# A change to a kernel

A Trainium2 kernel in Tile for eight cores. Each change is traced through the code before it is run; then its result is given, and at the end why.

## The inputs

From the reference program:

~~~python
kernel_name = 'mk_adj_ffn_d2_adj_r2_99be3e'
~~~

The reference program's inputs, by name, type and shape, before any split over the cores:

~~~text
x: bfloat16 [32, 256, 128]
adj: bfloat16 [256, 256]
L0_gnn_bias_in: bfloat16 [256, 128]
L0_gnn_bias_out: bfloat16 [256, 128]
L0_gnn_gate_w_in: bfloat16 [128, 1]
L0_gnn_gate_b_in: bfloat16 [256, 1]
L0_gnn_gate_w_out: bfloat16 [128, 1]
L0_gnn_gate_b_out: bfloat16 [256, 1]
L0_gnn_loop_gate: bfloat16 [128, 1]
L0_ffn_W1: bfloat16 [128, 512]
L0_ffn_b1: bfloat16 [512]
L0_ffn_Wg: bfloat16 [512, 8]
L0_ffn_bg: bfloat16 [8]
L0_ffn_Wd: bfloat16 [8, 512, 128]
L0_ffn_bd: bfloat16 [8, 128]
L1_gnn_Wg0: bfloat16 [128, 128]
L1_gnn_bg0: bfloat16 [128]
L1_gnn_Wg1: bfloat16 [128, 128]
L1_gnn_bg1: bfloat16 [128]
L1_gnn_Wih: bfloat16 [4, 512, 128]
L1_gnn_Whh: bfloat16 [4, 512, 128]
L1_gnn_bih: bfloat16 [4, 512]
L1_gnn_bhh: bfloat16 [4, 512]
L1_ffn_router_w: bfloat16 [8, 128]
L1_ffn_w1: bfloat16 [8, 341, 128]
L1_ffn_w2: bfloat16 [8, 128, 341]
L1_ffn_w3: bfloat16 [8, 341, 128]
~~~

## The kernel

This version passes the check below.

~~~python
import concourse.bass as bass
import concourse.tile as tile
from concourse import mybir
from concourse.masks import make_identity
BF = mybir.dt.bfloat16
F32 = mybir.dt.float32
AF = mybir.ActivationFunctionType
OP = mybir.AluOpType
AX = mybir.AxisListType
NB = 4
BUFS = {"Ym": 2, "sg": 2, "tg": 2, "cn": 2, "v": 2, "tcn": 2, "ht": 2, "xg": 3, "sa": 3, "hm": 3, "a1": 2, "a2": 2}
GROUPS = ((0, 1), (2, 3))
def input_shard_spec():
    return {"x": (("core_a", "core_b", "hbm"), None, None)}
def kernel(tc, ins, outs):
    nc = tc.nc
    x, adj, out = ins["x"], ins["adj"], outs[0]
    from contextlib import ExitStack
    with ExitStack() as es:
        cp = es.enter_context(tc.tile_pool(name="const", bufs=1))
        wks = [es.enter_context(tc.tile_pool(name="work%d" % g, bufs=2)) for g in range(2)]
        sms = [es.enter_context(tc.tile_pool(name="small%d" % g, bufs=2)) for g in range(2)]
        cur = [0]
        class _P:
            def __init__(self, pools):
                self.pools = pools
            def tile(self, shape, dt, name, tag):
                tag = tag or name
                g = cur[0]
                return self.pools[g].tile(
                    shape, dt, name="%s_g%d" % (name, g), tag=tag, bufs=BUFS.get(tag, 1))
        wk, sm = _P(wks), _P(sms)
        pps = [es.enter_context(tc.tile_pool(name="ps%d" % g, bufs=2, space=bass.MemoryType.PSUM)) for g in range(2)]
        pbig = es.enter_context(tc.tile_pool(name="psb", bufs=4, space=bass.MemoryType.PSUM))
        nc.scalar.preload_act_table_set("gelu_and_others")
        def ps(shape, dt=F32):
            return pps[cur[0]].tile(shape, dt, name="ps_g%d" % cur[0], tag="ps")
        def pb(shape, dt=F32):
            return pbig.tile(shape, dt, name="psb_t", tag="psb")
        idf = cp.tile([128, 128], F32, name="idf")
        make_identity(nc, idf[:])
        idb = cp.tile([128, 128], BF, name="idb")
        nc.vector.tensor_copy(idb[:], idf[:])
        mhalf = cp.tile([128, 4], F32, name="mhalf")
        nc.gpsimd.memset(mhalf[:], -0.5)
        gb3 = cp.tile([128, 2, 3], BF, name="gb3")
        nc.gpsimd.memset(gb3[:], 0.0)
        zero = cp.tile([64, 128], BF, name="zero")
        nc.gpsimd.memset(zero[:], 0.0)
        desc = cp.tile([128, 4, 8], F32, name="desc")
        nc.gpsimd.iota(
            desc[:], pattern=[[0, 4], [-1, 8]], base=8, channel_multiplier=0, allow_small_or_imprecise_dtypes=True
        )
        ones_c = cp.tile([128, 1], BF, name="ones_c")
        nc.gpsimd.memset(ones_c[:], 1.0)
        ind = cp.tile([8, 4], BF, name="ind")
        nc.gpsimd.memset(ind[:], 0.0)
        for o in (0, 4):
            nc.gpsimd.affine_select(
                out=ind[:], in_=ind[:], compare_op=OP.not_equal, fill=0.5, base=-o,
                pattern=[[-1, 4]], channel_multiplier=1,
            )
        nc.gpsimd.tensor_scalar(out=ind[:, 2:3], in0=ind[:, 2:3], scalar1=2.0, scalar2=None, op0=OP.mult)
        xs = cp.tile([128, NB, 2, 128], BF, name="xs")
        for g in range(2):
            nc.sync.dma_start(
                out=xs[:, 2 * g : 2 * g + 2], in_=x[2 * g : 2 * g + 2].rearrange("b (p t) d -> p b t d", t=2)
            )
        adjN = cp.tile([128, 2, 256], BF, name="adjN")
        nc.scalar.dma_start(out=adjN[:], in_=adj.rearrange("(t p) s -> p t s", p=128))
        gw3t = cp.tile([128, 3], BF, name="gw3t")
        for j, nm in enumerate(("L0_gnn_gate_w_in", "L0_gnn_gate_w_out", "L0_gnn_loop_gate")):
            nc.scalar.dma_start(out=gw3t[:, j : j + 1], in_=ins[nm][:, :])
        gw3 = gw3t[:]
        for j, nm in enumerate(("L0_gnn_gate_b_in", "L0_gnn_gate_b_out")):
            nc.sync.dma_start(out=gb3[:, :, j], in_=ins[nm].rearrange("(p t) o -> p (t o)", t=2))
        bin_ = cp.tile([128, 2, 128], BF, name="bin_")
        bout = cp.tile([128, 2, 128], BF, name="bout")
        nc.sync.dma_start(out=bin_[:], in_=ins["L0_gnn_bias_in"].rearrange("(p t) d -> p t d", t=2))
        nc.sync.dma_start(out=bout[:], in_=ins["L0_gnn_bias_out"].rearrange("(p t) d -> p t d", t=2))
        rows = cp.tile([16, 128], BF, name="rows")
        nc.sync.dma_start(out=rows[0:4, :], in_=ins["L0_ffn_b1"].rearrange("(g h) -> g h", h=128))
        nc.sync.dma_start(out=rows[4:12, :], in_=ins["L1_ffn_router_w"][:, :])
        W1 = cp.tile([128, 512], BF, name="W1")
        nc.sync.dma_start(out=W1[:], in_=ins["L0_ffn_W1"][:, :])
        Wg = cp.tile([128, 4, 8], BF, name="Wg")
        nc.sync.dma_start(out=Wg[:], in_=ins["L0_ffn_Wg"].rearrange("(k p) e -> p k e", p=128))
        bgB = cp.tile([128, 8], BF, name="bgB")
        nc.sync.dma_start(out=bgB[:], in_=ins["L0_ffn_bg"][:].partition_broadcast(128))
        WihT = cp.tile([128, 4, 4, 128], BF, name="WihT")
        WhhT = cp.tile([128, 4, 4, 128], BF, name="WhhT")
        nc.sync.dma_start_transpose(
            out=WihT[:].rearrange("d p g h -> d (p g h)"), in_=ins["L1_gnn_Wih"].rearrange("p j h -> (p j) h"))
        nc.sync.dma_start_transpose(
            out=WhhT[:, 1:4].rearrange("d p g h -> d (p g h)"),
            in_=ins["L1_gnn_Whh"][1:4].rearrange("p j h -> (p j) h"))
        Wd = cp.tile([128, 4, 8, 128], BF, name="Wd")
        for k in range(4):
            nc.sync.dma_start(
                out=Wd[:, k], in_=ins["L0_ffn_Wd"][:, k * 128 : (k + 1) * 128, :].rearrange("e p c -> p e c")
            )
        bdr = cp.tile([8, 128], BF, name="bdr")
        nc.sync.dma_start(out=bdr[:], in_=ins["L0_ffn_bd"][:, :])
        bg0r = cp.tile([1, 128], BF, name="bg0r")
        nc.sync.dma_start(out=bg0r[:], in_=ins["L1_gnn_bg0"].rearrange("(o h) -> o h", o=1))
        bg1B = cp.tile([128, 128], BF, name="bg1B")
        nc.sync.dma_start(out=bg1B[:], in_=ins["L1_gnn_bg1"][:].partition_broadcast(128))
        G0 = cp.tile([128, 128], BF, name="G0")
        G1 = cp.tile([128, 128], BF, name="G1")
        nc.sync.dma_start(out=G0[:], in_=ins["L1_gnn_Wg0"][:, :])
        nc.sync.dma_start(out=G1[:], in_=ins["L1_gnn_Wg1"][:, :])
        brow = cp.tile([8, 4, 128], BF, name="brow")
        nc.sync.dma_start(out=brow[0:4], in_=ins["L1_gnn_bih"].rearrange("p (g h) -> g p h", h=128))
        nc.sync.dma_start(out=brow[4:8], in_=ins["L1_gnn_bhh"].rearrange("p (g h) -> g p h", h=128))
        w1T = cp.tile([128, 2728], BF, name="w1T")
        w3T = cp.tile([128, 2728], BF, name="w3T")
        wtl = cp.tile([128, 2, 16], BF, name="wtl")
        w2T = cp.tile([128, 3, 1024], BF, name="w2T")
        w2f = ins["L1_ffn_w2"].rearrange("e c h -> (e c) h")
        HOFF = (0, 128, 213)
        for j, (t, nm) in enumerate(((w1T, "L1_ffn_w1"), (w3T, "L1_ffn_w3"))):
            f = ins[nm].rearrange("e h c -> (e h) c")
            nc.sync.dma_start_transpose(out=t[:, 0:2720], in_=f[0:2720, :])
            nc.sync.dma_start_transpose(out=wtl[:, j], in_=f[2712:2728, :])
        for k in range(3):
            nc.sync.dma_start_transpose(out=w2T[:, k], in_=w2f[:, HOFF[k] : HOFF[k] + 128])
        for j, t in enumerate((w1T, w3T)):
            nc.sync.dma_start(out=t[:, 2720:2728], in_=wtl[:, j, 8:16])
        nc.sync.dma_start(
            out=w2T[0:43, 2].rearrange("p (a b) -> p a b", b=128),
            in_=zero[0:43].unsqueeze(1).broadcast_to([43, 8, 128]))
        adjT = cp.tile([128, 2, 256], BF, name="adjT")
        atp = pb([128, 2, 256], BF)
        for mt in range(2):
            for tt in range(2):
                nc.tensor.transpose(atp[:, mt, tt * 128 : (tt + 1) * 128], adjN[:, tt, mt::2], idb[:])
        nc.scalar.copy(adjT[:], atp[:])
        rps = pb([128, 16], BF)
        nc.tensor.transpose(rps[:, 0:12], rows[0:12, :], idb[0:12, 0:12])
        colf = cp.tile([128, 16], F32, name="colf")
        nc.scalar.copy(colf[:, 0:12], rps[:, 0:12])
        b1c = colf[:, 0:4]
        rwT = colf[:, 4:12]
        rsp = pb([1, 256])
        for m in range(2):
            nc.tensor.matmul(rsp[:], lhsT=ones_c[:], rhs=adjT[:, m], start=m == 0, stop=m == 1)
        rsum = cp.tile([1, 2, 256], BF, name="rsum")
        for b in range(2):
            nc.scalar.copy(rsum[:, b], rsp[:])
        x1 = cp.tile([128, NB, 2, 128], F32, name="x1")
        x2 = cp.tile([128, NB, 2, 128], F32, name="x2")
        x3 = cp.tile([128, NB, 2, 128], F32, name="x3")
        def layernorm(src, tag, dt=BF):
            st = sm.tile([128, 4, 6], F32, name="st", tag="st")
            mv = sm.tile([128, 4, 2], F32, name="mv", tag="mv")
            for i in range(4):
                nc.vector.bn_stats(st[:, i], src[:, i])
                nc.vector.bn_aggr(mv[:, i], st[:, i])
            ve = sm.tile([128, 4], F32, name="ve", tag="ve")
            nc.gpsimd.tensor_scalar(out=ve[:], in0=mv[:, :, 1], scalar1=1e-5, scalar2=None, op0=OP.add)
            rs = sm.tile([128, 4], F32, name="rs", tag="rs")
            nc.gpsimd.tensor_tensor(out=rs[:], in0=ve[:], in1=mhalf[:], op=OP.pow)
            xn = wk.tile([128, 4, 128], dt, name="xn" + tag, tag="xn" + tag)
            for i in range(4):
                nc.vector.tensor_scalar(
                    out=xn[:, i], in0=src[:, i], scalar1=mv[:, i, 0:1], scalar2=rs[:, i : i + 1],
                    op0=OP.subtract, op1=OP.mult,
                )
            return xn
        def transpose4(src, tag):
            tp = ps([128, 4, 128], BF)
            for i in range(4):
                nc.tensor.transpose(tp[:, i], src[:, i], idb[:])
            t = wk.tile([128, 4, 128], BF, name="T" + tag, tag="T" + tag)
            nc.vector.tensor_copy(t[:], tp[:])
            return t
        def bc(ap, n):
            return ap.unsqueeze(2).broadcast_to([128, 4, n])
        def first_hot(L, m, tag):
            w = sm.tile([128, 4, 8], F32, name="w" + tag, tag="w" + tag)
            nc.vector.tensor_tensor(out=w[:], in0=L[:], in1=bc(m[:], 8), op=OP.is_equal)
            nc.vector.tensor_tensor(out=w[:], in0=w[:], in1=desc[:], op=OP.mult)
            wm = sm.tile([128, 4], F32, name="wm" + tag, tag="wm" + tag)
            nc.vector.tensor_reduce(out=wm[:], in_=w[:], axis=AX.X, op=OP.max)
            nc.vector.tensor_tensor(out=w[:], in0=w[:], in1=bc(wm[:], 8), op=OP.is_equal)
            return w
        def exps(L, m, tag):
            d = sm.tile([128, 4, 8], F32, name="d" + tag, tag="d" + tag)
            nc.vector.tensor_tensor(out=d[:], in0=L[:], in1=bc(m[:], 8), op=OP.subtract)
            t = sm.tile([128, 4, 8], F32, name="t" + tag, tag="t" + tag)
            nc.scalar.activation(t[:], d[:], AF.Tanh, scale=0.5)
            den = sm.tile([128, 4, 8], F32, name="de" + tag, tag="de" + tag)
            nc.vector.tensor_scalar(out=den[:], in0=t[:], scalar1=-1.0, scalar2=1.0, op0=OP.mult, op1=OP.add)
            nc.vector.reciprocal(den[:], den[:])
            nc.vector.scalar_tensor_tensor(
                out=t[:], in0=t[:], scalar=1.0, in1=den[:], op0=OP.add, op1=OP.mult
            )
            z = sm.tile([128, 4], F32, name="z" + tag, tag="z" + tag)
            nc.vector.reduce_sum(z[:], t[:], axis=AX.X)
            return t, z
        st = [dict() for _ in GROUPS]
        def tok(t, g):
            return t[:, 2 * g : 2 * g + 2].rearrange("p b t d -> p (b t) d")
        def gnn0(g):
            cur[0] = g
            src = tok(xs, g)
            xn = layernorm(src, "a")
            xnT = transpose4(xn, "a")
            gl = ps([128, 4, 3])
            for i in range(4):
                nc.tensor.matmul(gl[:, i], lhsT=xnT[:, i], rhs=gw3, start=True, stop=True)
            s = sm.tile([128, 4, 3], F32, name="s", tag="s")
            nc.vector.tensor_tensor(
                out=s[:].rearrange("p (b t) k -> p b t k", b=2),
                in0=gl[:].rearrange("p (b t) k -> p b t k", b=2),
                in1=gb3[:].unsqueeze(1).broadcast_to([128, 2, 2, 3]), op=OP.add,
            )
            nc.scalar.activation(s[:], s[:], AF.Tanh, scale=0.5)
            nc.vector.tensor_scalar(out=s[:], in0=s[:], scalar1=0.5, scalar2=0.5, op0=OP.mult, op1=OP.add)
            s12 = sm.tile([128, 4], F32, name="s12", tag="s12")
            nc.vector.tensor_tensor(out=s12[:], in0=s[:, :, 0], in1=s[:, :, 1], op=OP.add)
            mp = [pb([128, 2, 128]) for _ in range(2)]
            xnv = xn[:].rearrange("p (b t) d -> p b t d", b=2)
            for nt in range(2):
                for m in range(2):
                    nc.tensor.matmul(
                        mp[nt][:], lhsT=adjT[:, m, nt::2], rhs=xnv[:, :, m],
                        start=m == 0, stop=m == 1,
                    )
            pr = wk.tile([128, 4, 4, 128], BF, name="pr", tag="pr")
            acc = ps([128, 4, 128])
            for i in range(4):
                b, nt = divmod(i, 2)
                nc.vector.tensor_scalar(out=pr[:, i, 0], in0=xn[:, i], scalar1=s[:, i, 2:3], scalar2=None, op0=OP.mult)
                nc.scalar.activation(pr[:, i, 3], mp[nt][:, b], AF.Copy, scale=s12[:, i : i + 1])
                nc.scalar.activation(pr[:, i, 1], bin_[:, nt], AF.Copy, scale=s[:, i, 0:1])
                nc.vector.tensor_scalar(out=pr[:, i, 2], in0=bout[:, nt], scalar1=s[:, i, 1:2], scalar2=None, op0=OP.mult)
                for j in range(4):
                    nc.tensor.matmul(acc[:, i], lhsT=idb[:], rhs=pr[:, i, j], start=j == 0, stop=j == 3)
            nc.vector.scalar_tensor_tensor(
                out=tok(x1, g), in0=acc[:], scalar=0.0, in1=src, op0=OP.max, op1=OP.add)
        def ffn0(g):
            cur[0] = g
            xn = layernorm(tok(x1, g), "b")
            xT = transpose4(xn, "b")
            HT = wk.tile([128, 4, 512], BF, name="HT", tag="HT")
            for k in range(4):
                hp = pb([128, 512])
                nc.tensor.matmul(hp[:], lhsT=W1[:, k * 128 : (k + 1) * 128],
                                 rhs=xT[:].rearrange("p a b -> p (a b)"), start=True, stop=True)
                nc.scalar.activation(HT[:, k], hp[:], AF.Gelu, bias=b1c[:, k : k + 1])
            lp = ps([128, 4, 8])
            for i in range(4):
                for k in range(4):
                    nc.tensor.matmul(lp[:, i], lhsT=HT[:, k, i * 128 : (i + 1) * 128], rhs=Wg[:, k],
                                     start=k == 0, stop=k == 3)
            L = sm.tile([128, 4, 8], F32, name="L0", tag="L0")
            nc.vector.tensor_tensor(out=L[:], in0=lp[:], in1=bgB[:].unsqueeze(1).broadcast_to([128, 4, 8]), op=OP.add)
            m = sm.tile([128, 4], F32, name="m0", tag="m0")
            nc.vector.reduce_max(m[:], L[:], axis=AX.X)
            _, z = exps(L, m, "0")
            nc.vector.reciprocal(z[:], z[:])
            w = first_hot(L, m, "0")
            gt = sm.tile([128, 4, 8], F32, name="gt0", tag="gt0")
            nc.vector.tensor_tensor(out=gt[:], in0=w[:], in1=bc(z[:], 8), op=OP.mult)
            gtT = ps([8, 4, 128])
            for i in range(4):
                nc.tensor.transpose(gtT[:, i], gt[:, i], idf[:])
            gTs = wk.tile([8, 4, 128], BF, name="gTs", tag="gTs")
            nc.scalar.copy(gTs[:], gtT[:])
            accp = ps([128, 4, 128])
            for i in range(4):
                Ym = wk.tile([128, 8, 128], BF, name="Ym", tag="Ym")
                for half in range(2):
                    yp = pb([128, 4, 128])
                    for k in range(4):
                        nc.tensor.matmul(yp[:], lhsT=HT[:, k, i * 128 : (i + 1) * 128],
                                         rhs=Wd[:, k, half * 4 : half * 4 + 4], start=k == 0, stop=k == 3)
                    if half == 0:
                        nc.vector.tensor_tensor(
                            out=Ym[:, 0:4], in0=yp[:],
                            in1=gt[:, i, 0:4].unsqueeze(2).broadcast_to([128, 4, 128]), op=OP.mult)
                    else:
                        for e in range(4):
                            nc.scalar.activation(Ym[:, 4 + e], yp[:, e], AF.Copy, scale=gt[:, i, 4 + e : 5 + e])
                nc.tensor.matmul(accp[:, i], lhsT=gTs[:, i], rhs=bdr[:], start=True, stop=False, skip_group_check=True)
                for e in range(8):
                    nc.tensor.matmul(accp[:, i], lhsT=idb[:], rhs=Ym[:, e], start=False, stop=e == 7,
                                     skip_group_check=True)
            nc.vector.tensor_tensor(out=tok(x2, g), in0=accp[:], in1=tok(x1, g), op=OP.add)
        def gcn(g):
            cur[0] = g
            xn = layernorm(tok(x2, g), "c")
            zp = ps([128, 2, 256])
            for b in range(2):
                for m in range(2):
                    nc.tensor.matmul(zp[:, b], lhsT=xn[:, b * 2 + m], rhs=adjT[:, m], start=m == 0, stop=m == 1)
            zT = wk.tile([128, 512], BF, name="zT", tag="zT")
            nc.vector.tensor_copy(zT[:], zp[:].rearrange("p a b -> p (a b)"))
            hp = ps([128, 512])
            nc.tensor.matmul(hp[:], lhsT=G0[:], rhs=zT[:], start=True, stop=False)
            nc.tensor.matmul(hp[:], lhsT=bg0r[:], rhs=rsum[:].rearrange("p a b -> p (a b)"), start=False, stop=True)
            h1 = wk.tile([128, 512], BF, name="h1", tag="h1")
            nc.scalar.activation(h1[:], hp[:], AF.Relu)
            h1v = h1[:].rearrange("p (b t) -> p b t", b=2)
            up = ps([128, 4, 128])
            for i in range(4):
                nc.tensor.matmul(up[:, i], lhsT=h1v[:, i // 2, i % 2 :: 2], rhs=G1[:], start=True, stop=True)
            u = wk.tile([128, 4, 128], BF, name="u", tag="u")
            nc.vector.tensor_tensor(out=u[:], in0=up[:], in1=bg1B[:].unsqueeze(1).broadcast_to([128, 4, 128]), op=OP.add)
            h2p = ps([128, 2, 256])
            for b in range(2):
                for m in range(2):
                    nc.tensor.matmul(h2p[:, b], lhsT=u[:, b * 2 + m], rhs=adjT[:, m], start=m == 0, stop=m == 1)
            hh = wk.tile([128, 2, 256], BF, name="hh", tag="hh")
            nc.scalar.activation(hh[:], h2p[:], AF.Relu)
            st[g]["h"] = hh
        def halve_weights():
            for t, p0 in ((WihT, 0), (WhhT, 1)):
                nc.vector.tensor_scalar(out=t[:, p0:, 0:2], in0=t[:, p0:, 0:2], scalar1=0.5, scalar2=None, op0=OP.mult)
                nc.vector.tensor_scalar(out=t[:, p0:, 3], in0=t[:, p0:, 3], scalar1=0.5, scalar2=None, op0=OP.mult)
        def half_up(t):
            nc.vector.tensor_scalar(out=t, in0=t, scalar1=0.5, scalar2=0.5, op0=OP.mult, op1=OP.add)
        def lstm(g):
            cur[0] = g
            hin = st[g]["h"]
            h2 = cp.tile([128, 2, 256], BF, name="h2_%d" % g)
            for p in range(1, 5):
                nw = 256 // p
                n = 2 * nw
                C = None
                hs = None
                for s in range(p):
                    src = (hin if p == 1 else h2)[:, :, s : s + (nw - 1) * p + 1 : p]
                    fl = s > 0
                    sg = wk.tile([128, 4, 2, nw], BF, name="sg", tag="sg")
                    if p == 1:
                        banks = ((0,), (2,), (3,))
                    elif p == 4:
                        banks = ((0, 1, 2, 3),)
                    else:
                        banks = ((0, 1), (2, 3)) if fl else ((0,), (2, 3))
                    for gates in banks:
                        g0, ng = gates[0], len(gates)
                        zp = ps([128, ng, 2, nw])
                        nc.tensor.matmul(
                            zp[:].rearrange("p g b w -> p g (b w)"), lhsT=brow[:, p - 1],
                            rhs=ind[:, g0 : g0 + ng].unsqueeze(2).broadcast_to([8, ng, n]),
                            start=True, stop=False, skip_group_check=True)
                        for j, gate in enumerate(gates):
                            nc.tensor.matmul(zp[:, j], lhsT=WihT[:, p - 1, gate], rhs=src, start=False, stop=not fl,
                                             skip_group_check=True)
                        if fl:
                            for j, gate in enumerate(gates):
                                nc.tensor.matmul(zp[:, j], lhsT=WhhT[:, p - 1, gate], rhs=hs, start=False, stop=True,
                                                 skip_group_check=True)
                        nc.scalar.activation(sg[:, g0 : g0 + ng], zp[:], AF.Tanh)
                    half_up(sg[:, 0:2] if fl else sg[:, 0])
                    cn = wk.tile([128, 2, nw], BF, name="cn", tag="cn")
                    if fl:
                        v = wk.tile([128, 2, nw], BF, name="v", tag="v")
                        nc.vector.tensor_tensor(out=v[:], in0=sg[:, 1], in1=C[:], op=OP.mult)
                    nc.vector.tensor_tensor(out=cn[:], in0=sg[:, 0], in1=sg[:, 2], op=OP.mult)
                    if fl:
                        nc.vector.tensor_tensor(out=cn[:], in0=v[:], in1=cn[:], op=OP.add)
                    C = cn
                    tcn = wk.tile([128, 2, nw], BF, name="tcn", tag="tcn")
                    nc.scalar.activation(tcn[:], C[:], AF.Tanh)
                    half_up(sg[:, 3])
                    if s == p - 1:
                        dst = h2[:, :, p - 1 : p - 1 + (nw - 1) * p + 1 : p]
                    else:
                        ht = wk.tile([128, 2, nw], BF, name="ht", tag="ht")
                        dst = ht[:]
                        hs = dst
                    nc.vector.tensor_tensor(out=dst, in0=sg[:, 3], in1=tcn[:], op=OP.mult)
            hT = ps([128, 4, 128], BF)
            for i in range(4):
                nc.tensor.transpose(hT[:, i], h2[:, i // 2, i % 2 :: 2], idb[:])
            nc.vector.tensor_tensor(out=tok(x3, g), in0=hT[:], in1=tok(x2, g), op=OP.add)
        osb = cp.tile([128, NB, 2, 128], BF, name="osb")
        def router(g):
            cur[0] = g
            xn = layernorm(tok(x3, g), "d", F32)
            tp = ps([128, 4, 128])
            for i in range(4):
                nc.tensor.transpose(tp[:, i], xn[:, i], idf[:])
            xT32 = wk.tile([128, 4, 128], F32, name="xT32", tag="xT32")
            nc.vector.tensor_copy(xT32[:], tp[:])
            xT = wk.tile([128, 512], BF, name="xTm", tag="xTm")
            nc.scalar.copy(xT[:], tp[:].rearrange("p a b -> p (a b)"))
            lp = ps([128, 4, 8])
            for i in range(4):
                nc.tensor.matmul(lp[:, i], lhsT=xT32[:, i], rhs=rwT, start=True, stop=True)
            L = sm.tile([128, 4, 8], F32, name="L1", tag="L1")
            nc.vector.tensor_copy(L[:], lp[:])
            m = sm.tile([128, 4], F32, name="m1", tag="m1")
            nc.vector.reduce_max(m[:], L[:], axis=AX.X)
            E, z = exps(L, m, "1")
            o1 = first_hot(L, m, "1")
            L2 = sm.tile([128, 4, 8], F32, name="L2", tag="L2")
            nc.vector.scalar_tensor_tensor(out=L2[:], in0=o1[:], scalar=-3.0e38, in1=L[:], op0=OP.mult, op1=OP.add)
            m2 = sm.tile([128, 4], F32, name="m2", tag="m2")
            nc.vector.reduce_max(m2[:], L2[:], axis=AX.X)
            o2 = first_hot(L2, m2, "2")
            nc.vector.tensor_tensor(out=o2[:], in0=o2[:], in1=E[:], op=OP.mult)
            e2 = sm.tile([128, 4], F32, name="e2", tag="e2")
            nc.vector.reduce_sum(e2[:], o2[:], axis=AX.X)
            nc.vector.scalar_tensor_tensor(out=z[:], in0=z[:], scalar=1e-9, in1=e2[:], op0=OP.mult, op1=OP.add)
            nc.vector.tensor_scalar(out=z[:], in0=z[:], scalar1=1.0, scalar2=None, op0=OP.add)
            nc.vector.reciprocal(z[:], z[:])
            gt = sm.tile([128, 4, 8], F32, name="gt1", tag="gt1")
            nc.vector.tensor_tensor(out=gt[:], in0=o1[:], in1=o2[:], op=OP.add)
            nc.vector.tensor_tensor(out=gt[:], in0=gt[:], in1=bc(z[:], 8), op=OP.mult)
            gtT = ps([8, 4, 128])
            for i in range(4):
                nc.tensor.transpose(gtT[:, i], gt[:, i], idf[:])
            gTs = wk.tile([8, 512], BF, name="gTm", tag="gTm")
            nc.scalar.copy(gTs[:], gtT[:].rearrange("p a b -> p (a b)"))
            gB = wk.tile([128, 8, 512], BF, name="gB", tag="gB")
            for e in range(8):
                nc.sync.dma_start(out=gB[:, e], in_=gTs[e : e + 1, :].unsqueeze(1).broadcast_to([1, 128, 512]))
            st[g]["xT"], st[g]["gB"] = xT, gB
        def moe(g):
            cur[0] = g
            xT, gB = st[g]["xT"], st[g]["gB"]
            acc = ps([128, 512])
            steps = [(e, k) for e in range(8) for k in range(3)]
            p1s, hms, xgs = {}, {}, {}
            def issue_p1(j):
                e, k = steps[j]
                p1 = pb([128, 512])
                o = e * 341 + HOFF[k]
                nc.tensor.matmul(p1[:], lhsT=w1T[:, o : o + 128], rhs=xT[:], start=True, stop=True)
                a = wk.tile([128, 512], BF, name="sa", tag="sa")
                nc.scalar.activation(a[:], p1[:], AF.Silu)
                p1s[j] = a
            def issue_w2(j):
                e, k = steps[j]
                nc.tensor.matmul(acc[:], lhsT=w2T[:, k, e * 128 : (e + 1) * 128], rhs=hms[j][:],
                                 start=j == 0, stop=j == len(steps) - 1, skip_group_check=True)
            def issue_xg(e):
                xg = wk.tile([128, 512], BF, name="xg", tag="xg")
                eng = nc.vector if e % 2 == 0 else nc.gpsimd
                eng.tensor_tensor(out=xg[:], in0=gB[:, e], in1=xT[:], op=OP.mult)
                xgs[e] = xg
            issue_p1(0)
            issue_xg(0)
            issue_xg(1)
            for j, (e, k) in enumerate(steps):
                if j + 1 < len(steps):
                    issue_p1(j + 1)
                p3 = pb([128, 512])
                o = e * 341 + HOFF[k]
                nc.tensor.matmul(p3[:], lhsT=w3T[:, o : o + 128], rhs=xgs[e][:], start=True, stop=True)
                hm = wk.tile([128, 512], BF, name="hm", tag="hm")
                nc.vector.tensor_tensor(out=hm[:], in0=p3[:], in1=p1s[j][:], op=OP.mult)
                hms[j] = hm
                if k == 2 and e + 2 < 8:
                    issue_xg(e + 2)
                if j > 0:
                    issue_w2(j - 1)
            issue_w2(len(steps) - 1)
            yT = wk.tile([128, 512], F32, name="yT", tag="yT")
            nc.scalar.copy(yT[:], acc[:])
            yp = ps([128, 4, 128])
            for i in range(4):
                nc.tensor.transpose(yp[:, i], yT[:, i * 128 : (i + 1) * 128], idf[:])
            nc.vector.tensor_tensor(out=tok(osb, g), in0=yp[:], in1=tok(x3, g), op=OP.add)
        every = cp.tile([128, 2, 8, 512], BF, name="every")
        def finish(g):
            with tc.collective(replica_groups=[list(range(8))], shared_outs=[every[:, g]], sems=1) as cc:
                (recv,) = cc.sems
                cc.remote_dma_broadcast_einops(
                    every[:, g], osb[:, 2 * g : 2 * g + 2].rearrange("p b t d -> p (b t d)"), remote_sem=recv,
                    repeat="R p f -> S p R f")
                cc.wait_inc(recv, 16, acquire=[every[:, g]])
            ov = out.rearrange("(r q b) (p t) d -> p q r b (t d)", r=8, q=2, t=2)
            for r in range(8):
                (nc.sync if r % 2 == 0 else nc.scalar).dma_start(
                    out=ov[:, g, r], in_=every[:, g, r].rearrange("p (b f) -> p b f", b=2))
        gnn0(0)
        gnn0(1)
        ffn0(0)
        gcn(0)
        halve_weights()
        lstm(0)
        ffn0(1)
        gcn(1)
        lstm(1)
        router(0)
        moe(0)
        finish(0)
        router(1)
        moe(1)
        finish(1)
~~~

## The check

Each version is built for the chip and then run in the instruction-level simulator with its race detector on. The run must end, and the outputs must be finite and agree with the reference within bounds. A version can fail by a data race, a semaphore race, a deadlock, NaN or inf, wrong values, a read of memory that it has not written, or a refusal by the build. The simulator fills memory that was never written with NaN and refuses most reads of bytes that still belong to an earlier tile. Tile gives a tile its slot at its first write; tiles of one tag take their slots in the order in which the code first writes them, while other ready work may be reordered; a deadlock over slots is found when the kernel is built.

## Change 1, to the kernel above

~~~diff
--- before.py
+++ after.py
@@ -41,8 +41,6 @@
         make_identity(nc, idf[:])
         idb = cp.tile([128, 128], BF, name="idb")
         nc.vector.tensor_copy(idb[:], idf[:])
-        mhalf = cp.tile([128, 4], F32, name="mhalf")
-        nc.gpsimd.memset(mhalf[:], -0.5)
         gb3 = cp.tile([128, 2, 3], BF, name="gb3")
         nc.gpsimd.memset(gb3[:], 0.0)
         zero = cp.tile([64, 128], BF, name="zero")
@@ -53,13 +51,15 @@
         )
         ones_c = cp.tile([128, 1], BF, name="ones_c")
         nc.gpsimd.memset(ones_c[:], 1.0)
-        ind = cp.tile([8, 4], BF, name="ind")
+        ind = cp.tile([128, 4], BF, name="ind")
         nc.gpsimd.memset(ind[:], 0.0)
         for o in (0, 4):
             nc.gpsimd.affine_select(
                 out=ind[:], in_=ind[:], compare_op=OP.not_equal, fill=0.5, base=-o,
                 pattern=[[-1, 4]], channel_multiplier=1,
             )
+        brow = cp.tile([128, 4, 128], BF, name="brow")
+        nc.gpsimd.memset(brow[:], 0.0)
         nc.gpsimd.tensor_scalar(out=ind[:, 2:3], in0=ind[:, 2:3], scalar1=2.0, scalar2=None, op0=OP.mult)
         xs = cp.tile([128, NB, 2, 128], BF, name="xs")
         for g in range(2):
@@ -109,7 +109,6 @@
         G1 = cp.tile([128, 128], BF, name="G1")
         nc.sync.dma_start(out=G0[:], in_=ins["L1_gnn_Wg0"][:, :])
         nc.sync.dma_start(out=G1[:], in_=ins["L1_gnn_Wg1"][:, :])
-        brow = cp.tile([8, 4, 128], BF, name="brow")
         nc.sync.dma_start(out=brow[0:4], in_=ins["L1_gnn_bih"].rearrange("p (g h) -> g p h", h=128))
         nc.sync.dma_start(out=brow[4:8], in_=ins["L1_gnn_bhh"].rearrange("p (g h) -> g p h", h=128))
         w1T = cp.tile([128, 2728], BF, name="w1T")
@@ -156,10 +155,8 @@
             for i in range(4):
                 nc.vector.bn_stats(st[:, i], src[:, i])
                 nc.vector.bn_aggr(mv[:, i], st[:, i])
-            ve = sm.tile([128, 4], F32, name="ve", tag="ve")
-            nc.gpsimd.tensor_scalar(out=ve[:], in0=mv[:, :, 1], scalar1=1e-5, scalar2=None, op0=OP.add)
             rs = sm.tile([128, 4], F32, name="rs", tag="rs")
-            nc.gpsimd.tensor_tensor(out=rs[:], in0=ve[:], in1=mhalf[:], op=OP.pow)
+            nc.gpsimd.tensor_scalar(out=rs[:], in0=mv[:, :, 1], scalar1=1e-5, scalar2=-0.5, op0=OP.add, op1=OP.pow)
             xn = wk.tile([128, 4, 128], dt, name="xn" + tag, tag="xn" + tag)
             for i in range(4):
                 nc.vector.tensor_scalar(
@@ -245,7 +242,7 @@
             xT = transpose4(xn, "b")
             HT = wk.tile([128, 4, 512], BF, name="HT", tag="HT")
             for k in range(4):
-                hp = pb([128, 512])
+                hp = ps([128, 512])
                 nc.tensor.matmul(hp[:], lhsT=W1[:, k * 128 : (k + 1) * 128],
                                  rhs=xT[:].rearrange("p a b -> p (a b)"), start=True, stop=True)
                 nc.scalar.activation(HT[:, k], hp[:], AF.Gelu, bias=b1c[:, k : k + 1])
@@ -345,7 +342,7 @@
                         zp = ps([128, ng, 2, nw])
                         nc.tensor.matmul(
                             zp[:].rearrange("p g b w -> p g (b w)"), lhsT=brow[:, p - 1],
-                            rhs=ind[:, g0 : g0 + ng].unsqueeze(2).broadcast_to([8, ng, n]),
+                            rhs=ind[:, g0 : g0 + ng].unsqueeze(2).broadcast_to([128, ng, n]),
                             start=True, stop=False, skip_group_check=True)
                         for j, gate in enumerate(gates):
                             nc.tensor.matmul(zp[:, j], lhsT=WihT[:, p - 1, gate], rhs=src, start=False, stop=not fl,
@@ -424,7 +421,7 @@
         def moe(g):
             cur[0] = g
             xT, gB = st[g]["xT"], st[g]["gB"]
-            acc = ps([128, 512])
+            acc = ps([128, 4, 128])
             steps = [(e, k) for e in range(8) for k in range(3)]
             p1s, hms, xgs = {}, {}, {}
             def issue_p1(j):
@@ -437,8 +434,10 @@
                 p1s[j] = a
             def issue_w2(j):
                 e, k = steps[j]
-                nc.tensor.matmul(acc[:], lhsT=w2T[:, k, e * 128 : (e + 1) * 128], rhs=hms[j][:],
-                                 start=j == 0, stop=j == len(steps) - 1, skip_group_check=True)
+                for i in range(4):
+                    nc.tensor.matmul(acc[:, i], lhsT=hms[j][:, i * 128 : (i + 1) * 128],
+                                     rhs=w2T[:, k, e * 128 : (e + 1) * 128],
+                                     start=j == 0, stop=j == len(steps) - 1, skip_group_check=True)
             def issue_xg(e):
                 xg = wk.tile([128, 512], BF, name="xg", tag="xg")
                 eng = nc.vector if e % 2 == 0 else nc.gpsimd
@@ -461,12 +460,7 @@
                 if j > 0:
                     issue_w2(j - 1)
             issue_w2(len(steps) - 1)
-            yT = wk.tile([128, 512], F32, name="yT", tag="yT")
-            nc.scalar.copy(yT[:], acc[:])
-            yp = ps([128, 4, 128])
-            for i in range(4):
-                nc.tensor.transpose(yp[:, i], yT[:, i * 128 : (i + 1) * 128], idf[:])
-            nc.vector.tensor_tensor(out=tok(osb, g), in0=yp[:], in1=tok(x3, g), op=OP.add)
+            nc.vector.tensor_tensor(out=tok(osb, g), in0=acc[:], in1=tok(x3, g), op=OP.add)
         every = cp.tile([128, 2, 8, 512], BF, name="every")
         def finish(g):
             with tc.collective(replica_groups=[list(range(8))], shared_outs=[every[:, g]], sems=1) as cc:
@@ -489,8 +483,8 @@
         gcn(1)
         lstm(1)
         router(0)
+        router(1)
         moe(0)
         finish(0)
-        router(1)
         moe(1)
         finish(1)
~~~

### Trace

1. The diff, in order.
   - `mhalf` is deleted, with its memset.
   - `ind` grows from `[8, 4]` to `[128, 4]`.
   - `brow` moves up, grows from `[8, 4, 128]` to `[128, 4, 128]` and gains a GpSimd memset. Its two loads into partitions 0:4 and 4:8 stay.
   - In `layernorm`, `ve` goes. One GpSimd `tensor_scalar` (add 1e-5, pow -0.5) writes `rs`.
   - In `ffn0`, `hp` moves from tag `psb` to tag `ps` of group g.
   - In `lstm`, the bias matmul's `rhs` is broadcast to `[128, ng, n]`.
   - In `moe`, `acc` becomes `[128, 4, 128]`. `issue_w2` issues four matmuls with the operands swapped. `yT`, `yp` and the four transposes go, and the final add reads `acc` directly.
   - `router(1)` moves ahead of `moe(0)`.

2. `mhalf`: its only reader was `in1=mhalf[:]`, which the layernorm hunk removes. The new instruction computes (var + 1e-5) to the power -0.5 with immediates, from `mv[:, :, 1]`, in SBUF. GpSimd may read that, and `mv` is written by the four `bn_aggr` calls before it. The output `[128, 4]` matches four strided input elements. `rs` is read per column as `rs[:, i : i + 1]`, as before. The same pow operation was already run on this engine, now with an immediate exponent. The arithmetic is unchanged.

3. `ind` on 128 partitions: could rows 8 to 127 receive 0.5? The predicate value is p - i - o with i in 0..3. For o = 0 it is zero at p = i, and for o = 4 at p = i + 4. Row 127 gives 127 - 3 - 4 = 120, so it keeps the memset's 0. Every row is written by `nc.gpsimd.memset(ind[:], 0.0)`. Column 2 is doubled to 1.0 for p = 2 and 6, and zeros stay zeros.

4. `brow`: the contraction now covers 128 rows, so rows 8 to 127 must hold finite values. `nc.gpsimd.memset(brow[:], 0.0)` writes all of them. The two loads overwrite 0:4 and 4:8, and the overlap makes each load wait for the memset, with the wait generated from the tile's access history. The sum over K is the old eight terms plus 120 products of 0 and 0. The output `[128, ng, n]` has at most 512 fp32 columns: p = 1 gives 1 × 512, p = 2 gives 2 × 256, and p = 4 gives 4 × 128. Bytes per partition for `brow` stay 1024, because fewer partitions saved nothing, so SBUF does not grow there.

5. `hp` in `ffn0`: PSUM is 2 + 2 banks for `ps` plus 4 for `psb`, eight in all, unchanged. Within group g the `ps` order is `tp` of `transpose4`, `hp` k = 0..3, `lp`, `gtT`, `accp`. With two slots, `hp` k = 0 takes the second, k = 1 takes the one that `tp` left after `tensor_copy`, k = 2 waits for the Gelu of k = 0, and k = 3 waits for that of k = 1. `lp` needs a slot freed by the Gelu of k = 2. None of these releases depends on a later tile, so no cycle forms. `b1c` is written before, as it was.

6. `router(1)` before `moe(0)`: could it overwrite something that `moe(0)` needs? `xTm`, `gTm` and `gB` have one buffer each, but the `_P` wrapper picks `self.pools[g]`, so group 1 uses other pools. `st[0]` and `st[1]` are separate dicts. `moe(g)` sets `cur[0] = g` at its start, so its tiles go to the right pool. `router(1)` needs `x3` for group 1, written by `lstm(1)`, which precedes it. Router allocates only `ps` of group 1. The order is harmless.

7. `moe` slots: `acc` is first written by `issue_w2(0)` at j = 1 and held to the final add, taking one of two `ps` slots of the group. No other `ps` tile is requested in `moe` now. In `psb`, p1 and p3 rotate through four slots as before. The `hm` tag has 3 buffers: `hms[j-1]` is consumed at step j, so at most two are awaited. No wait is circular.

8. Shapes of the new w2 matmul: `hms[j]` is hidden × tokens, and `lhsT=hms[j][:, i * 128 : (i + 1) * 128]` is K = 128 hidden, M = 128 tokens. `rhs` is hidden × 128 outputs. The result is tokens × channels, which is what `acc[:, i]` needs for the add to `tok(x3, g)`. For k = 2 the duplicate hidden rows 0:43 are zeroed in `w2T`, so they still contribute nothing. The final add has one PSUM input and one SBUF input, as VectorE permits. Dropping the transposes is consistent.

9. The start flags: what happens to the four column groups in one bank? `acc` is 4 × 128 × 4 = 2048 bytes, exactly one bank. The flag is `start=j == 0`, inside `for i in range(4)`. The four groups are open together, since the j loop is outside.
   - j = 0, i = 0: start. Bits of the bank are cleared, columns 0..127 are written, and their bits set.
   - j = 0, i = 1: start again. By the Trainium skill's PSUM page, a first matmul clears the written-bits of the whole 2 KiB bank over the quadrants written, not only its own columns. M = 128, so that is all four quadrants. The bits of columns 0..127 become clear and their data stays. Columns 128..255 are written and set.
   - j = 0, i = 2: bits of 0..255 are clear, 256..383 set.
   - j = 0, i = 3: bits of 0..383 are clear, 384..511 set.

10. Next trip, j = 1 (e = 0, k = 1), no start. For i = 0 the bits of columns 0..127 are clear, so the matmul overwrites the j = 0 partial sum and sets the bits. The same happens for i = 1 and i = 2. For i = 3 the bits are set, so it adds. From j = 2 to a middle trip such as j = 12 all bits are set and every matmul adds, as at j = 23. The final `acc` therefore holds steps 1..23 for i = 0, 1, 2 and steps 0..23 for i = 3.

11. Does the neighbouring `accp` in `ffn0` contradict this? There, each i opens with `start=True` and finishes all eight `e` matmuls before the next i starts. Later clears leave completed data in place, and nothing accumulates on it afterwards. In `lstm` one bias matmul with start covers all of `zp`, and the rest add. Neither interleaves starts, so `moe` differs in substance. `skip_group_check=True` also turns off the group check that might object.

12. Size of the loss: step 0 is expert 0, hidden units 0..127 of 341. The gate enters through `xgs[0]`, so every token that routes to expert 0 among its top two, in three of the four token tiles of both groups, loses more than a third of that expert's hidden units. Tokens not routed there lose a zero contribution. Everything stays finite, and PE writes to one bank complete in program order, so this is no race. Whether the size exceeds the bounds depends on the drawn weights, which are not printed, but an omitted partial sum of this size is far above bf16 rounding of the FFN term.

13. Weighing: the layernorm, bias, slot and order changes close. The one fault is certain on every schedule: the starts for i = 1..3 at j = 0 clear the bits of earlier columns, and j = 1 overwrites them. The forecast is finite but wrong outputs, with a small chance that the loss hides within the bounds.

Verdict before the run: it gives wrong values (chance of passing: 9 in 100).

### Result

The version was refused by the build.

~~~text
AssertionError: tensor_scalar on nc.gpsimd: op0=add and op1=pow must each be one of bypass, add, subtract, mult, max, min, is_equal, is_gt, is_ge, is_le, is_lt, the Pool engine's TENSOR_SCALAR op set (neuron-cc: NCC_IXCG966 "Instruction engine check failed (Pool)"; a bit-vector op pair is a Vector-engine-only form there, NCC_IBIR766). not_equal and the bit-vector ops run on nc.vector.tensor_scalar; divide, pow, mod and abs_max on neither engine's tensor_scalar
~~~

## Trying a fix

The message names `op0=add` and `op1=pow` on `nc.gpsimd`: the fused `rs` line of `layernorm`, the only `tensor_scalar` with pow. Pow is missing from that engine's listed set, and VectorE's form refuses it too. Step 2 took the earlier pow as proof, but that one was a `tensor_tensor`. A repair needs that form with a tensor exponent, so `mhalf` returns; `ve` stays deleted, since the add can write `rs` and pow can update it in place. The refusal came before any run, so the fault of steps 9 and 10 stands as well: four starts at j = 0 clear one bank in turn. It is mended here too, by a start at i = 0 alone; the other three tiles then find clear bits and overwrite, and j = 1 adds.

~~~diff
--- before.py
+++ after.py
@@ -42,4 +42,6 @@
         idb = cp.tile([128, 128], BF, name="idb")
         nc.vector.tensor_copy(idb[:], idf[:])
+        mhalf = cp.tile([128, 4], F32, name="mhalf")
+        nc.gpsimd.memset(mhalf[:], -0.5)
         gb3 = cp.tile([128, 2, 3], BF, name="gb3")
         nc.gpsimd.memset(gb3[:], 0.0)
@@ -157,5 +159,6 @@
                 nc.vector.bn_aggr(mv[:, i], st[:, i])
             rs = sm.tile([128, 4], F32, name="rs", tag="rs")
-            nc.gpsimd.tensor_scalar(out=rs[:], in0=mv[:, :, 1], scalar1=1e-5, scalar2=-0.5, op0=OP.add, op1=OP.pow)
+            nc.gpsimd.tensor_scalar(out=rs[:], in0=mv[:, :, 1], scalar1=1e-5, scalar2=None, op0=OP.add)
+            nc.gpsimd.tensor_tensor(out=rs[:], in0=rs[:], in1=mhalf[:], op=OP.pow)
             xn = wk.tile([128, 4, 128], dt, name="xn" + tag, tag="xn" + tag)
             for i in range(4):
@@ -438,5 +441,5 @@
                     nc.tensor.matmul(acc[:, i], lhsT=hms[j][:, i * 128 : (i + 1) * 128],
                                      rhs=w2T[:, k, e * 128 : (e + 1) * 128],
-                                     start=j == 0, stop=j == len(steps) - 1, skip_group_check=True)
+                                     start=j == 0 and i == 0, stop=j == len(steps) - 1, skip_group_check=True)
             def issue_xg(e):
                 xg = wk.tile([128, 512], BF, name="xg", tag="xg")
~~~

Both GpSimd instructions use forms that the passing kernel built; the in-place pow reads and writes the same four elements on the same partitions. `mhalf` adds 32 bytes per partition. In `moe` one start clears the bank, so all four tiles keep steps 0 to 23. The remaining risk is the order of the four j = 0 matmuls, whose columns are disjoint: i = 0 must come first. They share one input `hms[0]` and follow code order, so that risk is small. Chance of passing: 88 in 100.

The patched version passed the check.

The run confirms that the build accepts the split form and that the outputs agree; the patched version was not run on a chip. The patch cures the refusal. It gives up the single instruction, the removal of `mhalf` and the starts for i = 1..3; `ve` stays deleted and the rest of the change stays. The start hunk was not run alone, so the loss from the four starts is not measured. The printed code shows no other `tensor_scalar` with pow. The try's words "A repair needs that form with a tensor exponent" were too strict: a reciprocal on VectorE followed by a `Sqrt` activation is another way to the same quantity, though it was not tried here.

## Why change 1 failed

The deciding rule comes from the message: each op of a GpSimd `tensor_scalar` must be in that instruction's own set. The assertion rejects the instruction itself, whatever its buffers or order. Before the change the `tensor_scalar` of `layernorm` carried only the add, and the exponent reached GpSimd as a tensor.

The second fault rests on the Trainium skill's PSUM page: a first matmul clears the written-bits of its whole bank over the quadrants it writes. One matmul per step, covering all of `acc`, protected these lines before.

On a chip. The build refuses this version, so no program exists and nothing reaches a chip.

The trace in hindsight. Step 2 went wrong: "The same pow operation was already run on this engine, now with an immediate exponent." It checked memory, shape and arithmetic, and took an op legal in one instruction to be legal in another on the same engine. The `tensor_scalar` printed beside that pow did only the add, which gave a reason to doubt the fold. Step 13 then closed "the layernorm" change outright. Its words "The one fault" were false too, and the forecast of finite but wrong outputs missed the refusal.

Steps 9 and 10 hold by the PSUM page. The patched version does not have that fault.

To carry over. When a change folds two instructions into one `tensor_scalar`, check each op against the set which that instruction accepts on that engine; `pow` accepted in a GpSimd `tensor_tensor` does not make it legal in `tensor_scalar`.
